# A change to a kernel

A Trainium2 kernel in raw Bass. Each change is traced through the code before it is run; then its result is given, and at the end why.

## The inputs

From the reference program:

~~~python
kernel_name = 'mk_dlrm_tower_d1_rec_r8_702ea5'
~~~

The reference program's inputs, by name, type and shape:

~~~text
r_dense_x: float32 [2048, 128]
ids: int32 [2048, 26]
tbl_0: float32 [1250, 128]
tbl_1: float32 [12500, 128]
tbl_2: float32 [1250, 128]
tbl_3: float32 [125000, 128]
tbl_4: float32 [1250, 128]
tbl_5: float32 [1250, 128]
tbl_6: float32 [1000, 128]
tbl_7: float32 [1000, 128]
tbl_8: float32 [12500, 128]
tbl_9: float32 [1000, 128]
tbl_10: float32 [1000, 128]
tbl_11: float32 [1000, 128]
tbl_12: float32 [1000, 128]
tbl_13: float32 [1250, 128]
tbl_14: float32 [12500, 128]
tbl_15: float32 [1000, 128]
tbl_16: float32 [1000, 128]
tbl_17: float32 [12500, 128]
tbl_18: float32 [12500, 128]
tbl_19: float32 [1000, 128]
tbl_20: float32 [12500, 128]
tbl_21: float32 [1250, 128]
tbl_22: float32 [1000, 128]
tbl_23: float32 [1250, 128]
tbl_24: float32 [1250, 128]
tbl_25: float32 [12500, 128]
W_top1: float32 [479, 512]
b_top1: float32 [512]
W_top2: float32 [512, 256]
b_top2: float32 [256]
W_top3: float32 [256, 1]
~~~

## The kernel

This version passes the check below. Parts that the changes do not touch are left out, as marked.

~~~python
from contextlib import ExitStack
import concourse.bass as bass
from concourse import mybir
F32 = mybir.dt.float32
F32R = mybir.dt.float32r
I32 = mybir.dt.int32
I16 = mybir.dt.int16
ALU = mybir.AluOpType
ACT = mybir.ActivationFunctionType
B, D, F = 2048, 128, 26
NF = F + 1
H1, H2 = 512, 256
P = 128
TILE = P
STEP = 2 * TILE
TILES, STEPS = B // TILE, B // STEP
N1, N2 = H1 // P, H2 // P
OH_FIELDS = (6, 7, 9, 10, 11, 12, 15, 16, 19, 22)
# ... lines 19 to 29 stand in the diff
SLOT_OF = (F,) + GATHERED + OH_FIELDS
# ... lines 31 to 37 stand in the diff
GBANKS = GROUPS // BANKG
GCOLS = SM * NF
DQ, DB = 4, 3
LAST_D = DQ * DB + 1
LAST_N = NF // DB
KZ = DQ * NF + LAST_N
ROW_J = NF + LAST_D
Z_DMAS = DQ + DB
TURN_DMAS = 2 * S4
assert NF * (NF - 1) // 2 == NF * LAST_D and LAST_N * DB == NF and KZ <= P
def chunk_rows(k):
    return min(P, OH_ROWS - P * k)
def tower_kernel(nc, x, ids_g, ids_oh, gathered, oh_tables, w1_pairs, w1_dense, w2, w3, b1, b2, out):
    ctx = ExitStack()
    with ctx:
        sb = lambda name, shape, dt=F32: ctx.enter_context(nc.sbuf_tensor(name, shape, dt))
        ps = lambda name, shape: ctx.enter_context(nc.psum_tensor(name, shape, F32))
        sem = lambda name: ctx.enter_context(nc.semaphore(name))
        ident = sb("ident", [P, P])
        row_i = sb("row_i", [P, KT], I32)
        row_of = sb("row_of", [P, KT])
        tab = sb("tab", [P, NOH, 2, KT, D], F32R)
        w1_sb = sb("w1_sb", [P, 2, DB + 1, H1], F32R)
        w2_sb = sb("w2_sb", [P, 2, N1, H2], F32R)
        w3_sb = sb("w3_sb", [P, N2])
        b1_sb = sb("b1_sb", [P, N1])
# ... lines 64 to 73 stand in the diff
        xl = sb("xl", [P, STEP], F32R)
        h1 = sb("h1", [P, N1 // 2, STEP])
        h1h = sb("h1h", [P, N1, STEP], F32R)
        h1l = sb("h1l", [P, N1, STEP], F32R)
        assert N2 == N1 // 2
        h2 = h1
        y_sb = sb("y_sb", [1, STEP])
# ... lines 81 to 95 stand in the diff
        onehot_made = sem("onehot_made")
        onehot_used = sem("onehot_used")
        unit_kept = sem("unit_kept")
        quad_turned = sem("quad_turned")
        quad_kept = sem("quad_kept")
        gram_done = sem("gram_done")
        gram_kept = [sem(f"gram_kept{h}") for h in range(2)]
        turn_out = [sem(f"turn_out{u}") for u in range(2)]
        z_in = [sem(f"z_in{u}") for u in range(2)]
        z_h = sem("z_h")
        z_l = sem("z_l")
        x_h = sem("x_h")
        x_l = sem("x_l")
        w1_done = sem("w1_done")
        w1_last = sem("w1_last")
        h1_h = sem("h1_h")
        h1_l = sem("h1_l")
        w2_done = sem("w2_done")
        h2_made = sem("h2_made")
        w3_done = sem("w3_done")
        y_made = sem("y_made")
        y_out = sem("y_out")
# ... lines 118 to 125 stand in the diff
                chunks.append((n, ks))
        TAB_CHUNKS = len(chunks)
        chunks += [("w1", b) for b in range(DB + 1)] + [("w2", a) for a in range(2)]
# ... lines 129 to 135 stand in the diff
            n, ks = chunks[c]
            at = stage_of(c)
            if n == "w1":
                kz = P if ks == DB else KZ
                src = w1_dense if ks == DB else w1_pairs[:, ks, :]
                return [(src, at[0:kz, :], w1_sb[0:kz, 0, ks, :], w1_sb[0:kz, 1, ks, :])]
            if n == "w2":
                cs = slice(ks * N1 // 2, (ks + 1) * N1 // 2)
                at = at.rearrange("p (c n) -> p c n", n=H2)
                return [(w2[:, cs, :], at, w2_sb[:, 0, cs, :], w2_sb[:, 1, cs, :])]
            full = [k for k in ks if chunk_rows(k) == P]
            at = at.rearrange("p (k d) -> p k d", d=D)
            a, b = full[0], full[-1] + 1
            pieces = [(oh_tables[n][P * a:P * b, :].rearrange("(k p) d -> p k d", p=P), at[:, 0:b - a, :],
                       tab[:, n, 0, a:b, :], tab[:, n, 1, a:b, :])]
            for k in ks:
                r = chunk_rows(k)
                if r < P:
# ... lines 154 to 169 stand in the diff
            return HALF_P * (s // SM) + NF * (s % SM), s % SM
        def strip_out(u, s):
            p, c = strip_at(s)
            to = turn[u].ap().rearrange("(s i) n -> s i n", s=S4)
            own = gram[p:p + NF, c].rearrange("p j g -> p (j g)")
            return [(own, to[s, :, 0:NF * GROUPS]), (own[:, 0:LAST_D * GROUPS], to[s, :, NF * GROUPS:])]
        def z_back(u):
            row = ROW_J * GROUPS
            to = f32(zl[:, u]).rearrange("p s d g -> p s (d g)")
            return [(bass.AP(turn[u], (DB * q + 1) * GROUPS, [[row + GROUPS, NF], [NF * row, S4], [1, DB * GROUPS]]),
                     to[NF * q:NF * (q + 1), :, :]) for q in range(DQ)] + [
                    (bass.AP(turn[u], LAST_D * GROUPS + LAST_N * blk * (row + GROUPS),
# ... lines 182 to 188 stand in the diff
            return ps_g[h % 2][0:P, 0:BANKG * GCOLS].rearrange("p (g c) -> p c g", c=GCOLS)
        @block.gpsimd
        def _(pool):
            nc.gpsimd.memset(ident[:], 0.0).then_inc(consts_made, 1)
            nc.gpsimd.iota(row_i[:], pattern=[[P, KT]], base=0, channel_multiplier=1).then_inc(consts_made, 1)
# ... lines 194 to 196 left out
            def gather(tile):
# ... lines 198 to 200 left out
                for k, slots in enumerate(QUADS):
                    if tile >= 2:
                        pool.wait_ge(quad_turned, quad_at(tile - 2, k) + 1)
                    for v in slots:
                        if SLOT_OF[v] == F:
# ... lines 206 to 210 left out
            for tile in range(TILES):
                gather(tile)
        @block.sync
        def _(sp):
            def load_x(tile):
                u = tile % 2
# ... lines 217 to 227 stand in the diff
                for src, at, _, _ in chunk_parts(c):
                    sp.dma_start(at, src).then_inc(chunk_in[c % NSTAGE], 16)
            def spread(tile):
                u = tile % 2
                for h in range(2):
                    sp.wait_ge(gram_kept[h], GBANKS // 2 * (tile + 1))
                if tile >= 2:
                    sp.wait_ge(z_in[u], Z_DMAS * 16 * (tile // 2))
                for s in range(S4 // 2 if tile == TILES - 1 else S4):
                    for src, to in strip_out(u, s):
                        sp.dma_start(to, src).then_inc(turn_out[u], 16)
            def fetch_z(tile):
                u = tile % 2
# ... lines 241 to 246 stand in the diff
            def store_y(t):
                sp.wait_ge(y_made, t + 1)
                sp.dma_start(out.rearrange("b o -> o b")[:, STEP * t:STEP * (t + 1)], y_sb[:]).then_inc(y_out, 16)
            sp.dma_start(idx[:, 0, :], ids_g[:, 0, :]).then_inc(idx_in[0], 16)
            for c in range(4):
                load_chunk(c)
            sp.dma_start(idx[:, 1:, :], ids_g[:, 1:, :]).then_inc(idx_in[1], 16)
# ... lines 254 to 287 stand in the diff
            store_y(STEPS - 1)
            sp.wait_ge(y_out, 16 * STEPS)
        @block.scalar
        def _(act):
            def chunk(c):
                act.wait_ge(chunk_in[c % NSTAGE], chunk_count(c))
# ... lines 294 to 310 stand in the diff
                    act.wait_ge(turn_out[(tile - 1) % 2], TURN_DMAS * 16 * ((tile + 1) // 2))
                for h in range(1, GBANKS, 2):
                    act.wait_ge(gram_done, GBANKS * tile + h + 1)
                    nc.scalar.copy(gram_of(h), products_of(h)).then_inc(gram_kept[h % 2], 1)
            def split_z(t, u):
                act.wait_ge(z_in[u], Z_DMAS * 16 * (t + 1))
                nc.scalar.copy(zh[0:KZ, u], f32(zl[0:KZ, u])).then_inc(z_h, 1)
            def split_x(t):
                act.wait_ge(quad_kept, quad_at(2 * t + 1, 0) + 1)
                nc.scalar.copy(by_strip(xh[:]), x_of(t)).then_inc(x_h, 1)
            def layer1(t, bank):
                act.wait_ge(w1_done, 2 * t + bank + 1)
                if t and bank == 0:
                    act.wait_ge(w3_done, t)
                if 2 * t + bank:
                    act.wait_ge(h1_l, 4 * t + 2 * bank)
                for i in range(2):
                    n = 2 * bank + i
                    nc.scalar.activation(h1[:, i, :], ps_l[bank][:, i, :], ACT.Relu, bias=b1_sb[:, n:n + 1])
                    nc.scalar.activation(h1h[:, n, :], ps_l[bank][:, i, :], ACT.Relu, bias=b1_sb[:, n:n + 1]
                                         ).then_inc(h1_h, 1)
            def last_layer1(n):
                act.wait_ge(w1_last, n + 1)
                act.wait_ge(w3_done, STEPS - 1)
                act.wait_ge(h1_l, 4 * (STEPS - 1) + max(0, n - 1))
# ... lines 336 to 338 left out
            def layer2(t):
                act.wait_ge(w2_done, t + 1)
                if t:
                    act.wait_ge(w3_done, t)
# ... lines 343 to 351 stand in the diff
            nc.scalar.copy(row_of[:], row_i[:]).then_inc(consts_made, 1)
            act.wait_ge(small_in, 48)
# ... lines 354 to 426 stand in the diff
            split_x(t)
            keep_quad(b, 3)
            keep_quad(b, 4)
            split_z(t, 0)
            keep_gram(b)
            for h in range(2):
                act.wait_ge(gram_kept[h], GBANKS // 2 * TILES)
            act.wait_ge(z_in[1], Z_DMAS * 16 * (STEPS - 1))
            for s in range(S4 // 2, S4):
                for src, to in strip_out(1, s):
                    act.dma_start(to, src).then_inc(turn_out[1], 16)
            layer2(t - 1)
            act.wait_ge(w1_done, 2 * t)
            act.wait_ge(turn_out[1], TURN_DMAS * 16 * STEPS)
            for src, to in z_back(1)[DQ:]:
                act.dma_start(to, src).then_inc(z_in[1], 16)
            split_z(t, 1)
            for n in range(N1):
                last_layer1(n)
            layer2(t)
        @block.vector
        def _(dve):
            def chunk(c):
                dve.wait_ge(chunk_h, c + 1)
# ... lines 451 to 472 stand in the diff
                for h in range(0, GBANKS, 2):
                    dve.wait_ge(gram_done, GBANKS * tile + h + 1)
                    nc.vector.tensor_copy(gram_of(h), products_of(h)).then_inc(gram_kept[h % 2], 1)
            def split_z(t, u):
                dve.wait_ge(z_h, 2 * t + u + 1)
                nc.vector.tensor_tensor(zl[0:KZ, u], f32(zl[0:KZ, u]), f32(zh[0:KZ, u]), ALU.subtract
                                        ).then_inc(z_l, 1)
            def split_x(t):
                dve.wait_ge(x_h, t + 1)
                nc.vector.tensor_tensor(by_strip(xl[:]), x_of(t), by_strip(f32(xh[:])), ALU.subtract).then_inc(x_l, 1)
            def layer1(t, bank):
                for i in range(2):
                    n = 2 * bank + i
                    dve.wait_ge(h1_h, 4 * t + n + 1)
                    nc.vector.tensor_tensor(h1l[:, n, :], h1[:, i, :], f32(h1h[:, n, :]), ALU.subtract).then_inc(h1_l, 1)
            def keep_y(t):
                dve.wait_ge(w3_done, t + 1)
                if t:
                    dve.wait_ge(y_out, 16 * t)
                nc.vector.tensor_copy(y_sb[:].rearrange("p (u g s) -> p u s g", g=GROUPS, s=S4),
                                      by_strip(ps_l[1][0:1, 0, :])).then_inc(y_made, 1)
# ... lines 494 to 543 stand in the diff
            layer1(t, 1)
# ... lines 545 to 568 stand in the diff
                if m >= 2:
                    pe.wait_ge(quad_kept, m - 1)
                if k == 0:
                    pe.wait_ge(x_in[u], 16 * (tile // 2 + 1))
                n = sum(1 for v in QUADS[k] if SLOT_OF[v] != F)
                pe.wait_ge(rows_in[u][k], 16 * n * (tile // 2 + 1))
                for i, v in enumerate(QUADS[k]):
# ... lines 576 to 591 stand in the diff
            def w1_part(n, wp, blk):
                return w1_sb[0:P if blk == DB else KZ, wp, blk, P * n:P * (n + 1)]
            def z_part(vp, blk, a, b):
                if blk == DB:
                    return (xh, xl)[vp][:, TILE * a:TILE * b]
                return (zh, zl)[vp][0:KZ, a:b, :, blk, :].rearrange("p u s g -> p (u s) g")
            PRODUCTS = ((0, 0), (0, 1), (1, 0))
            def layer1(t, bank):
                if bank == 0:
                    pe.wait_ge(z_l, 2 * t + 2)
                    pe.wait_ge(x_l, t + 1)
                    if t:
                        pe.wait_ge(h2_made, t)
                elif t:
                    pe.wait_ge(y_made, t)
                for i in range(2):
                    n = 0
                    for wp, vp in PRODUCTS:
                        for blk in range(DB + 1):
                            last = nc.tensor.matmul(ps_l[bank][:, i, :], w1_part(2 * bank + i, wp, blk), z_part(vp, blk, 0, 2),
                                                    start=n == 0, stop=n == 3 * (DB + 1) - 1)
                            n += 1
                last.then_inc(w1_done, 1)
            def last_layer1():
                t = STEPS - 1
                pe.wait_ge(x_l, t + 1)
                for n in range(N1):
                    for wp, vp in PRODUCTS:
                        nc.tensor.matmul(last_bank(n), w1_part(n, wp, DB), z_part(vp, DB, 0, 2),
                                         start=(wp, vp) == (0, 0), stop=False, skip_group_check=True)
                pe.wait_ge(z_l, 2 * t + 1)
                for n in range(N1):
                    for wp, vp in PRODUCTS:
                        for blk in range(DB):
                            nc.tensor.matmul(last_bank(n)[:, 0:TILE], w1_part(n, wp, blk), z_part(vp, blk, 0, 1),
                                             start=False, stop=False, skip_group_check=True)
                pe.wait_ge(z_l, 2 * t + 2)
                for n in range(N1):
                    for wp, vp in PRODUCTS:
                        for blk in range(DB):
                            last = nc.tensor.matmul(last_bank(n)[:, TILE:STEP], w1_part(n, wp, blk),
                                                    z_part(vp, blk, 1, 2), start=False,
                                                    stop=(wp, blk) == (1, DB - 1), skip_group_check=True)
                    last.then_inc(w1_last, 1)
            def layer2(t):
                if t == STEPS - 1:
                    pe.wait_ge(h2_made, t)
                for c in range(N1):
                    pe.wait_ge(h1_l, 4 * t + c + 1)
                    for n in range(N2):
                        for i, (wp, v) in enumerate(((0, h1h), (0, h1l), (1, h1h))):
                            last = nc.tensor.matmul(ps_l[0][:, n, :], w2_sb[:, wp, c, P * n:P * (n + 1)], v[:, c, :],
                                                    start=(c, n, i) == (0, 0, 0), stop=(c, n, i) == (N1 - 1, N2 - 1, 2),
                                                    skip_group_check=True)
                last.then_inc(w2_done, 1)
            def layer3(t):
                pe.wait_ge(h2_made, t + 1)
                if t == STEPS - 1:
                    pe.wait_ge(y_made, t)
                for n in range(N2):
                    last = nc.tensor.matmul(ps_l[1][0:1, 0, :], w3_sb[:, n:n + 1], h2[:, n, :],
                                            start=n == 0, stop=n == N2 - 1)
                last.then_inc(w3_done, 1)
# ... lines 655 to 708 stand in the diff
            quad(b, 1)
            layer1(t - 1, 0)
            quad(b, 2)
            layer1(t - 1, 1)
            quad(b, 3)
            quad(b, 4)
            products(b)
            layer2(t - 1)
            layer3(t - 1)
            last_layer1()
            layer2(t)
            layer3(t)
def kernel(**inputs):
    import numpy as np
    import concourse.bacc as bacc
    from concourse.bass_utils import run_bass_kernel_spmd
# ... lines 725 to 732 stand in the diff
    row = np.zeros((NF, NF), np.int64)
    a, b = np.triu_indices(NF, k=1)
    row[a, b] = row[b, a] = np.arange(pairs)
    vec = np.array(SLOT_OF)
    laid = np.zeros((KZ, DB, H1), w1.dtype)
    for blk in range(DB):
        for q in range(DQ):
            i = np.arange(NF)
            laid[q * NF + i, blk] = w1[row[vec[i], vec[(i + DB * q + blk + 1) % NF]]]
        i = LAST_N * blk + np.arange(LAST_N)
        laid[DQ * NF:, blk] = w1[row[vec[i], vec[(i + LAST_D) % NF]]]
    arrays["w1_pairs"] = laid
    arrays["w1_dense"] = np.ascontiguousarray(w1[pairs:])
    arrays["w2"] = np.ascontiguousarray(arrays.pop("W_top2").reshape(N1, P, H2).transpose(1, 0, 2))
    arrays["w3"] = np.ascontiguousarray(arrays.pop("W_top3").reshape(N2, P).T)
    arrays["b1"] = np.ascontiguousarray(arrays.pop("b_top1").reshape(N1, P).T)
    arrays["b2"] = np.ascontiguousarray(arrays.pop("b_top2").reshape(N2, P).T)
    nc = bacc.Bacc("TRN2", target_bir_lowering=False, num_devices=1, dynamic_dma_scratch_size=8192)
    ap = {name: nc.dram_tensor(name, a.shape, mybir.dt.from_np(a.dtype), kind="ExternalInput").ap()
          for name, a in arrays.items()}
    out = nc.dram_tensor("y", (B, 1), F32, kind="ExternalOutput").ap()
    tower_kernel(nc, ap["r_dense_x"], ap["ids_g"], ap["ids_oh"], [ap[f"tbl_{f}"] for f in GATHERED],
                 [ap[f"tbl_{f}"] for f in OH_FIELDS], ap["w1_pairs"], ap["w1_dense"],
                 ap["w2"], ap["w3"], ap["b1"], ap["b2"], out)
    return run_bass_kernel_spmd(nc, [arrays], core_ids=[0]).results[0]["y"]
~~~

## The check

Each version is built for the chip and then run in the instruction-level simulator with its race detector on. The run must end, and the outputs must be finite and agree with the reference within bounds. A version can fail by a data race, a semaphore race, a deadlock, NaN or inf, wrong values, a read of memory that it has not written, or a refusal by the build. The simulator fills memory that was never written with NaN and refuses most reads of bytes that still belong to an earlier tile.

## Change 1, to the kernel above

~~~diff
--- before.py
+++ after.py
@@ -19,11 +19,10 @@
 OH_ROWS = 1000
 NOH = len(OH_FIELDS)
 KT = -(-OH_ROWS // P)
-KB = 1
-UNIT = 2
-UNITS = NOH // UNIT
-FILLS = KT // KB
+WIDE = 4 * TILE
+WIDES = B // WIDE
 BUFS = 4
+SLOTS = 5
 GATHERED = tuple(f for f in range(F) if f not in OH_FIELDS)
 NG = len(GATHERED)
 NV = NG + 1
@@ -31,7 +30,7 @@
 QF = 4
 QUADS = [range(a, min(NV, a + QF)) for a in range(0, NV, QF)]
 NQ = len(QUADS)
-assert NOH % UNIT == 0 and KT % KB == 0
+assert NOH == 2 * SLOTS
 S4, SM, HALF_P = 4, 2, 64
 GROUPS = TILE // S4
 BANKG = 8
@@ -64,10 +63,13 @@
         b2_sb = sb("b2_sb", [P, N2])
         idx = sb("idx", [P, TILES, NG], I32)
         rows = [sb(f"rows{u}", [P, NV, D]) for u in range(2)]
-        ids_b = sb("ids_b", [P, NOH, STEP], I16)
-        onehot = [sb(f"onehot{r}", [P, KB, UNIT, STEP], F32R) for r in range(BUFS)]
-        emb = [sb(f"emb{e}", [P, STEP, NF]) for e in range(2)]
+        ids_b = sb("ids_b", [P, SLOTS, WIDE], I16)
+        onehot = [sb(f"onehot{r}", [P, WIDE], F32R) for r in range(BUFS)]
+        emb = sb("emb", [P, WIDE, NF])
         gram = sb("gram", [P, SM, NF, GROUPS])
+        NSTAGE = 9
+        with nc.sbuf_tensor("stage", [P, NSTAGE, 512], F32) as stage:
+            pass
         zh = sb("zh", [P, 2, S4, DB, GROUPS], F32R)
         zl = sb("zl", [P, 2, S4, DB, GROUPS], F32R)
         xh = sb("xh", [P, STEP], F32R)
@@ -81,15 +83,15 @@
         turn = [nc.dram_tensor(f"turn{u}", (S4 * NF, ROW_J * GROUPS), F32) for u in range(2)]
         ps_t = [ps(f"ps_t{i}", [P, QF, TILE]) for i in range(2)]
         ps_g = [ps(f"ps_g{i}", [P, 512]) for i in range(2)]
-        ps_o = [ps(f"ps_o{i}", [P, UNIT, STEP]) for i in range(2)]
+        ps_o = [ps(f"ps_o{i}", [P, WIDE]) for i in range(2)]
         ps_l = [ps(f"ps_l{i}", [P, 2, STEP]) for i in range(2)]
         consts_made = sem("consts_made")
         small_in = sem("small_in")
         idx_in = [sem(f"idx_in{i}") for i in range(2)]
-        ids_in = [sem(f"ids_in{o}") for o in range(UNITS)]
+        ids_in = [sem(f"ids_in{o}") for o in range(SLOTS)]
         x_in = [sem(f"x_in{u}") for u in range(2)]
         rows_in = [[sem(f"rows_in{u}_{k}") for k in range(NQ)] for u in range(2)]
-        chunk_in = [sem(f"chunk_in{r}") for r in range(13)]
+        chunk_in = [sem(f"chunk_in{r}") for r in range(NSTAGE)]
         chunk_h = sem("chunk_h")
         chunk_l = sem("chunk_l")
         gram_zeroed = sem("gram_zeroed")
@@ -118,8 +120,6 @@
         block = ctx.enter_context(nc.Block())
         f32 = lambda ap: ap.bitcast(F32)
         x_t = x.rearrange("(t p) d -> t p d", p=TILE)
-        stage = emb[1][:].rearrange("p a b -> p (a b)")
-        NSTAGE = 13
         chunks = []
         for n in range(NOH):
             for ks in (range(0, KT // 2), range(KT // 2, KT)):
@@ -129,7 +129,7 @@
         NCHUNKS = len(chunks)
         LOADS = [sum(1 for k in ks if chunk_rows(k) < P) + 1 if n not in ("w1", "w2") else 1 for n, ks in chunks]
         def stage_of(c):
-            return stage[:, 512 * (c % NSTAGE):512 * (c % NSTAGE + 1)]
+            return stage[:, c % NSTAGE, :]
         def chunk_count(c):
             return 16 * sum(LOADS[b] for b in range(c + 1) if b % NSTAGE == c % NSTAGE)
         def chunk_parts(c):
@@ -154,16 +154,17 @@
                     pieces.append((oh_tables[n][P * k:P * k + r, :], at[0:r, k - a, :],
                                    tab[0:r, n, 0, k, :], tab[0:r, n, 1, k, :]))
             return pieces
-        def unit_at(t, o):
-            return t * UNITS + o
-        def fill_at(t, o, h):
-            return (t * UNITS + o) * FILLS + h
+        def unit_at(w, o):
+            return w * NOH + o
+        def fill_at(w, o, k):
+            return (w * NOH + o) * KT + k
         def quad_at(tile, k):
             return tile * NQ + k
-        def by_vector(e, a, b, c0, c1):
-            return emb[e][:, c0:c1, a:b]
+        def at_tile(tile):
+            return TILE * (tile % (WIDE // TILE))
         def x_of(t):
-            return emb[t % 2][:].rearrange("p (u g s) f -> p u s g f", u=2, s=S4)[:, :, :, :, 0]
+            at = at_tile(2 * t)
+            return emb[:, at:at + STEP, :].rearrange("p (u g s) f -> p u s g f", u=2, s=S4)[:, :, :, :, 0]
         def by_strip(ap):
             return ap.rearrange("p (u s g) -> p u s g", s=S4, g=GROUPS)
         def strip_at(s):
@@ -182,7 +183,8 @@
                              [[row + GROUPS, LAST_N], [NF * row, S4], [1, GROUPS]]),
                      f32(zl[DQ * NF:KZ, u, :, blk, :])) for blk in range(DB)]
         def last_bank(n):
-            return (ps_o[0], ps_o[1], ps_t[0], ps_t[1])[n][:].rearrange("p a b -> p (a b)")[:, 0:STEP]
+            return (ps_o[0][:], ps_o[1][:], ps_t[0][:, 0:2, :].rearrange("p a b -> p (a b)"),
+                    ps_t[1][:, 0:2, :].rearrange("p a b -> p (a b)"))[n][:, 0:STEP]
         def gram_of(h):
             return gram[0:P].rearrange("p s j g -> p (s j) g")[:, :, BANKG * h:BANKG * (h + 1)]
         def products_of(h):
@@ -217,11 +219,12 @@
                 if tile >= 2:
                     sp.wait_ge(quad_turned, quad_at(tile - 2, 0) + 1)
                 sp.dma_start(rows[u][:, 0, :], x_t[tile]).then_inc(x_in[u], 16)
-            def load_ids(t, o):
-                if t:
-                    sp.wait_ge(onehot_made, fill_at(t - 1, o, FILLS - 1) + 1)
-                fs = slice(UNIT * o, UNIT * (o + 1))
-                sp.dma_start(ids_b[:, fs, :], ids_oh[t, fs, :].partition_broadcast(P)).then_inc(ids_in[o], 16)
+            def load_ids(w, o):
+                n = unit_at(w, o)
+                if n >= SLOTS:
+                    sp.wait_ge(onehot_made, KT * (n - SLOTS + 1))
+                sp.dma_start(ids_b[:, n % SLOTS, :], ids_oh[o, WIDE * w:WIDE * (w + 1)].partition_broadcast(P)
+                             ).then_inc(ids_in[n % SLOTS], 16)
             def load_chunk(c):
                 if c >= NSTAGE:
                     sp.wait_ge(chunk_l, c - NSTAGE + 1)
@@ -241,6 +244,8 @@
                 t = tile // 2
                 if t:
                     sp.wait_ge(w1_done, 2 * t)
+                else:
+                    sp.wait_ge(chunk_l, NCHUNKS)
                 sp.wait_ge(turn_out[u], TURN_DMAS * 16 * (tile // 2 + 1))
                 for src, to in z_back(u)[:DQ] if tile == TILES - 1 else z_back(u):
                     sp.dma_start(to, src).then_inc(z_in[u], 16)
@@ -254,34 +259,47 @@
             load_x(0)
             for c in range(4, NCHUNKS):
                 load_chunk(c)
-                if c == 12:
+                if c == 10:
                     load_x(1)
+                if c >= 12 and c % 2 == 0 and c < 12 + 2 * SLOTS:
+                    load_ids(0, SLOTS + (c - 12) // 2)
             load_x(2)
-            for o in range(UNITS):
-                load_ids(1, o)
+            load_x(3)
             spread(0)
             fetch_z(0)
-            load_x(3)
-            for o in range(UNITS):
-                load_ids(2, o)
-            for t in range(1, STEPS):
-                spread(2 * t - 1)
-                fetch_z(2 * t - 1)
-                if t + 1 < STEPS:
-                    load_x(2 * t + 2)
-                if t + 2 < STEPS:
-                    load_ids(t + 2, 0)
-                    load_ids(t + 2, 1)
-                    load_ids(t + 2, 2)
-                spread(2 * t)
-                fetch_z(2 * t)
-                if t + 1 < STEPS:
-                    load_x(2 * t + 3)
-                if t + 2 < STEPS:
-                    load_ids(t + 2, 3)
-                    load_ids(t + 2, 4)
-                if t + 1 < STEPS:
-                    store_y(t - 1)
+            spread(1)
+            fetch_z(1)
+            for o in range(SLOTS):
+                load_ids(1, o)
+            load_x(4)
+            spread(2)
+            load_x(5)
+            fetch_z(2)
+            for w in range(1, WIDES):
+                a = 4 * w
+                spread(a - 1)
+                load_ids(w, SLOTS)
+                fetch_z(a - 1)
+                load_ids(w, SLOTS + 1)
+                load_x(a + 2)
+                store_y(2 * w - 2)
+                load_ids(w, SLOTS + 2)
+                load_ids(w, SLOTS + 3)
+                load_x(a + 3)
+                load_ids(w, SLOTS + 4)
+                spread(a)
+                fetch_z(a)
+                spread(a + 1)
+                fetch_z(a + 1)
+                store_y(2 * w - 1)
+                if w + 1 < WIDES:
+                    for o in range(SLOTS):
+                        load_ids(w + 1, o)
+                    load_x(a + 4)
+                spread(a + 2)
+                if w + 1 < WIDES:
+                    load_x(a + 5)
+                fetch_z(a + 2)
             spread(TILES - 1)
             fetch_z(TILES - 1)
             store_y(STEPS - 2)
@@ -294,17 +312,16 @@
                 for _, at, hi, _ in chunk_parts(c):
                     last = nc.scalar.copy(hi, at)
                 last.then_inc(chunk_h, 1)
-            def keep_unit(t, o):
-                n = unit_at(t, o)
-                act.wait_ge(onehot_used, fill_at(t, o, FILLS - 1) + 1)
-                a = NV + UNIT * o
-                nc.scalar.copy(by_vector(t % 2, a, a + UNIT, 0, STEP), ps_o[n % 2][:].rearrange("p f b -> p b f")).then_inc(unit_kept, 1)
+            def keep_unit(w, o):
+                n = unit_at(w, o)
+                act.wait_ge(onehot_used, KT * (n + 1))
+                nc.scalar.copy(emb[:, :, NV + o], ps_o[n % 2][:]).then_inc(unit_kept, 1)
             def keep_quad(tile, k):
                 m = quad_at(tile, k)
                 a, b = QUADS[k][0], QUADS[k][-1] + 1
-                cols = TILE * (tile % 2)
+                cols = slice(at_tile(tile), at_tile(tile) + TILE)
                 act.wait_ge(quad_turned, m + 1)
-                nc.scalar.copy(by_vector(tile // 2 % 2, a, b, cols, cols + TILE), ps_t[m % 2][:, 0:b - a, :].rearrange("p f b -> p b f")
+                nc.scalar.copy(emb[:, cols, a:b], ps_t[m % 2][:, 0:b - a, :].rearrange("p f b -> p b f")
                                ).then_inc(quad_kept, 1)
             def keep_gram(tile):
                 if tile:
@@ -343,9 +360,8 @@
                 for n in range(N2):
                     last = nc.scalar.activation(h2[:, n, :], ps_l[0][:, n, :], ACT.Relu, bias=b2_sb[:, n:n + 1])
                 last.then_inc(h2_made, 1)
-            for o in range(UNITS):
-                fs = slice(UNIT * o, UNIT * (o + 1))
-                act.dma_start(ids_b[:, fs, :], ids_oh[0, fs, :].partition_broadcast(P)).then_inc(ids_in[o], 16)
+            for o in range(SLOTS):
+                act.dma_start(ids_b[:, o, :], ids_oh[o, 0:WIDE].partition_broadcast(P)).then_inc(ids_in[o], 16)
             for dst, src in ((b1_sb, b1), (b2_sb, b2), (w3_sb, w3)):
                 act.dma_start(dst[:], src).then_inc(small_in, 16)
             act.wait_ge(consts_made, 2)
@@ -354,73 +370,118 @@
             def chunks_to(a, b):
                 for c in range(a, b):
                     chunk(c)
-            chunks_to(0, 4)
+            def first_half(w):
+                a, b = 4 * w, 4 * w + 1
+                keep_unit(w, 0)
+                keep_unit(w, 1)
+                keep_quad(a, 0)
+                keep_unit(w, 2)
+                keep_quad(a, 1)
+                keep_unit(w, 3)
+                split_z(2 * w - 1, 1)
+                keep_quad(a, 2)
+                keep_unit(w, 4)
+                keep_quad(a, 3)
+                keep_unit(w, 5)
+                keep_quad(a, 4)
+                keep_unit(w, 6)
+                keep_quad(b, 0)
+                keep_unit(w, 7)
+                keep_quad(b, 1)
+                keep_unit(w, 8)
+                keep_quad(b, 2)
+                keep_unit(w, 9)
+                keep_gram(a)
+                keep_quad(b, 3)
+                keep_quad(b, 4)
+                layer1(2 * w - 1, 0)
+                layer1(2 * w - 1, 1)
+                split_x(2 * w)
+                keep_gram(b)
+                layer2(2 * w - 1)
+            chunks_to(0, 6)
+            keep_unit(0, 0)
             keep_quad(0, 0)
-            chunks_to(4, 6)
-            keep_unit(0, 0)
             chunks_to(6, 8)
+            keep_unit(0, 1)
             keep_quad(0, 1)
-            chunks_to(8, 11)
-            keep_unit(0, 1)
+            chunks_to(8, 10)
+            keep_unit(0, 2)
             keep_quad(0, 2)
-            chunks_to(11, 15)
-            keep_unit(0, 2)
+            chunks_to(10, 12)
+            keep_unit(0, 3)
             keep_quad(0, 3)
             keep_quad(0, 4)
-            chunks_to(15, 19)
+            chunks_to(12, 14)
+            keep_unit(0, 4)
+            chunks_to(14, 16)
+            keep_unit(0, 5)
             keep_quad(1, 0)
-            keep_unit(0, 3)
-            chunks_to(19, NCHUNKS)
-            keep_unit(0, 4)
+            chunks_to(16, 18)
+            keep_unit(0, 6)
+            keep_quad(1, 1)
+            chunks_to(18, 20)
+            keep_unit(0, 7)
+            keep_quad(1, 2)
+            chunks_to(20, 23)
+            keep_unit(0, 8)
+            keep_quad(1, 3)
+            chunks_to(23, NCHUNKS)
+            keep_unit(0, 9)
+            keep_quad(1, 4)
+            act.wait_ge(chunk_l, NCHUNKS)
             split_x(0)
             keep_gram(0)
-            keep_quad(1, 1)
-            act.wait_ge(chunk_l, NCHUNKS)
-            keep_unit(1, 0)
-            keep_quad(1, 2)
-            keep_unit(1, 1)
-            keep_quad(1, 3)
-            keep_unit(1, 2)
-            keep_quad(1, 4)
-            keep_unit(1, 3)
+            keep_quad(2, 0)
+            keep_quad(2, 1)
+            keep_gram(1)
+            keep_quad(2, 2)
             split_z(0, 0)
-            keep_unit(1, 4)
-            keep_gram(1)
-            for t in range(1, STEPS - 1):
-                a, b = 2 * t, 2 * t + 1
-                keep_quad(a, 0)
-                keep_unit(t + 1, 0)
-                keep_quad(a, 1)
-                keep_unit(t + 1, 1)
-                keep_quad(a, 2)
-                split_z(t - 1, 1)
-                keep_unit(t + 1, 2)
-                keep_quad(a, 3)
-                keep_quad(a, 4)
-                layer1(t - 1, 0)
-                keep_gram(a)
-                keep_quad(b, 0)
-                layer1(t - 1, 1)
-                split_x(t)
-                keep_quad(b, 1)
-                keep_unit(t + 1, 3)
-                keep_quad(b, 2)
-                layer2(t - 1)
-                keep_quad(b, 3)
-                split_z(t, 0)
-                keep_unit(t + 1, 4)
-                keep_quad(b, 4)
-                keep_gram(b)
+            keep_quad(2, 3)
+            keep_quad(2, 4)
+            keep_gram(2)
+            keep_quad(3, 0)
+            keep_quad(3, 1)
+            split_z(0, 1)
+            layer1(0, 0)
+            keep_quad(3, 2)
+            layer1(0, 1)
+            split_x(1)
+            keep_quad(3, 3)
+            layer2(0)
+            split_z(1, 0)
+            keep_quad(3, 4)
+            keep_gram(3)
+            for w in range(1, WIDES - 1):
+                first_half(w)
+                c, d = 4 * w + 2, 4 * w + 3
+                keep_quad(c, 0)
+                split_z(2 * w, 0)
+                for k in range(1, NQ):
+                    keep_quad(c, k)
+                keep_gram(c)
+                keep_quad(d, 0)
+                split_z(2 * w, 1)
+                layer1(2 * w, 0)
+                keep_quad(d, 1)
+                layer1(2 * w, 1)
+                split_x(2 * w + 1)
+                keep_quad(d, 2)
+                keep_quad(d, 3)
+                layer2(2 * w)
+                split_z(2 * w + 1, 0)
+                keep_quad(d, 4)
+                keep_gram(d)
+            first_half(WIDES - 1)
             t, a, b = STEPS - 1, TILES - 2, TILES - 1
             keep_quad(a, 0)
-            keep_quad(a, 1)
-            split_z(t - 1, 1)
-            keep_quad(a, 2)
-            keep_quad(a, 3)
-            keep_quad(a, 4)
+            split_z(t - 1, 0)
+            for k in range(1, NQ):
+                keep_quad(a, k)
             keep_gram(a)
             keep_quad(b, 0)
             keep_quad(b, 1)
+            split_z(t - 1, 1)
             layer1(t - 1, 0)
             keep_quad(b, 2)
             layer1(t - 1, 1)
@@ -451,22 +512,19 @@
                 for _, at, hi, lo in chunk_parts(c):
                     last = nc.vector.tensor_tensor(lo, at, f32(hi), ALU.subtract)
                 last.then_inc(chunk_l, 1)
-            def make(t, o, h):
-                n = fill_at(t, o, h)
-                if h == 0:
-                    dve.wait_ge(ids_in[o], 16 * t + 16)
+            def make(w, o, k):
+                n = fill_at(w, o, k)
+                u = unit_at(w, o)
+                if k == 0:
+                    dve.wait_ge(ids_in[u % SLOTS], 16 * (u // SLOTS + 1))
                 if n >= BUFS:
                     dve.wait_ge(onehot_used, n - BUFS + 1)
-                for i in range(KB):
-                    k = KB * h + i
-                    r = chunk_rows(k)
-                    last = nc.vector.tensor_scalar(onehot[n % BUFS][0:r, i], ids_b[0:r, UNIT * o:UNIT * (o + 1), :],
-                                                   row_of[0:r, k:k + 1], None, ALU.is_equal)
-                last.then_inc(onehot_made, 1)
-            def makes(t, first, end):
-                if t < STEPS:
-                    for n in range(first, end):
-                        make(t, n // FILLS, n % FILLS)
+                r = chunk_rows(k)
+                nc.vector.tensor_scalar(onehot[n % BUFS][0:r, :], ids_b[0:r, u % SLOTS, :], row_of[0:r, k:k + 1],
+                                        None, ALU.is_equal).then_inc(onehot_made, 1)
+            def makes(w, first, end):
+                for n in range(first, end):
+                    make(w, n // KT, n % KT)
             def keep_gram(tile):
                 if tile:
                     dve.wait_ge(turn_out[(tile - 1) % 2], TURN_DMAS * 16 * ((tile + 1) // 2))
@@ -494,50 +552,52 @@
             for i in range(2):
                 nc.vector.memset(ps_g[i][:], 0.0).then_inc(gram_zeroed, 1)
             dve.wait_ge(consts_made, 4)
-            per = TAB_CHUNKS // UNITS
+            ALL = NOH * KT
             makes(0, 0, BUFS)
-            for c in range(per):
+            chunk(0)
+            chunk(1)
+            for c in range(2, TAB_CHUNKS):
                 chunk(c)
-            for o in range(1, UNITS):
-                for c in range(per * o, per * (o + 1)):
-                    chunk(c)
-                    n = FILLS * (o - 1) + BUFS + FILLS // per * (c - per * o)
-                    makes(0, n, n + FILLS // per)
-            makes(0, FILLS * (UNITS - 1) + BUFS, FILLS * UNITS)
+                makes(0, KT // 2 * (c - 1), KT // 2 * c)
+            makes(0, ALL - BUFS, ALL)
             for c in range(TAB_CHUNKS, NCHUNKS):
                 chunk(c)
-            makes(1, 0, BUFS)
             split_x(0)
             keep_gram(0)
-            makes(1, BUFS, 4 * FILLS)
+            keep_gram(1)
             split_z(0, 0)
-            makes(1, 4 * FILLS, UNITS * FILLS)
-            makes(2, 0, BUFS)
-            keep_gram(1)
-            for t in range(1, STEPS - 1):
-                a, b = 2 * t, 2 * t + 1
-                makes(t + 1, BUFS, 2 * FILLS + 2)
-                split_z(t - 1, 1)
-                makes(t + 1, 2 * FILLS + 2, 3 * FILLS + BUFS)
-                layer1(t - 1, 0)
+            keep_gram(2)
+            split_z(0, 1)
+            layer1(0, 0)
+            layer1(0, 1)
+            split_x(1)
+            split_z(1, 0)
+            makes(1, 0, BUFS)
+            keep_gram(3)
+            for w in range(1, WIDES):
+                a = 4 * w
+                makes(w, BUFS, 2 * BUFS)
+                keep_y(2 * w - 2)
+                makes(w, 2 * BUFS, 5 * BUFS)
+                split_z(2 * w - 1, 1)
+                makes(w, 5 * BUFS, ALL)
                 keep_gram(a)
-                makes(t + 1, 3 * FILLS + BUFS, 3 * FILLS + BUFS + 2)
-                layer1(t - 1, 1)
-                split_x(t)
-                makes(t + 1, 3 * FILLS + BUFS + 2, 4 * FILLS + BUFS)
-                split_z(t, 0)
-                makes(t + 1, 4 * FILLS + BUFS, UNITS * FILLS)
-                makes(t + 2, 0, BUFS)
-                keep_y(t - 1)
-                keep_gram(b)
-            t, a, b = STEPS - 1, TILES - 2, TILES - 1
-            split_z(t - 1, 1)
-            keep_gram(a)
-            layer1(t - 1, 0)
-            layer1(t - 1, 1)
-            split_x(t)
-            split_z(t, 0)
-            keep_gram(b)
+                layer1(2 * w - 1, 0)
+                layer1(2 * w - 1, 1)
+                split_x(2 * w)
+                keep_gram(a + 1)
+                split_z(2 * w, 0)
+                keep_y(2 * w - 1)
+                keep_gram(a + 2)
+                split_z(2 * w, 1)
+                layer1(2 * w, 0)
+                layer1(2 * w, 1)
+                split_x(2 * w + 1)
+                split_z(2 * w + 1, 0)
+                if w + 1 < WIDES:
+                    makes(w + 1, 0, BUFS)
+                keep_gram(a + 3)
+            t = STEPS - 1
             keep_y(t - 1)
             split_z(t, 1)
             layer1(t, 0)
@@ -545,24 +605,19 @@
             keep_y(t)
         @block.tensor
         def _(pe):
-            def unit(t, o):
-                n = unit_at(t, o)
+            def unit(w, o):
+                n = unit_at(w, o)
                 if n >= 2:
                     pe.wait_ge(unit_kept, n - 1)
-                if t == 0:
-                    pe.wait_ge(chunk_l, 2 * UNIT * (o + 1))
-                for h in range(FILLS):
-                    m = fill_at(t, o, h)
+                if w == 0:
+                    pe.wait_ge(chunk_l, 2 * (o + 1))
+                for k in range(KT):
+                    m = fill_at(w, o, k)
+                    r = chunk_rows(k)
                     pe.wait_ge(onehot_made, m + 1)
-                    for i in range(KB):
-                        k = KB * h + i
-                        r = chunk_rows(k)
-                        for j in range(UNIT):
-                            for part in range(2):
-                                last = nc.tensor.matmul(
-                                    ps_o[n % 2][:, j, :], tab[0:r, UNIT * o + j, part, k, :],
-                                    onehot[m % BUFS][0:r, i, j, :], start=(k, j, part) == (0, 0, 0),
-                                    stop=(k, j, part) == (KT - 1, UNIT - 1, 1), skip_group_check=True)
+                    for part in range(2):
+                        last = nc.tensor.matmul(ps_o[n % 2][:], tab[0:r, o, part, k, :], onehot[m % BUFS][0:r, :],
+                                                start=(k, part) == (0, 0), stop=(k, part) == (KT - 1, 1))
                     last.then_inc(onehot_used, 1)
             def quad(tile, k):
                 u, m = tile % 2, quad_at(tile, k)
@@ -576,16 +631,15 @@
                     last = nc.tensor.transpose(ps_t[m % 2][:, i, :], rows[u][:, v, :], ident[:])
                 last.then_inc(quad_turned, 1)
             def products(tile):
-                t, cols = tile // 2, TILE * (tile % 2)
                 pe.wait_ge(quad_kept, quad_at(tile, NQ - 1) + 1)
-                pe.wait_ge(unit_kept, unit_at(t, UNITS - 1) + 1)
+                pe.wait_ge(unit_kept, unit_at(tile // 4, NOH - 1) + 1)
                 for h in range(GBANKS):
                     if tile or h >= 2:
                         pe.wait_ge(gram_kept[h % 2], (GBANKS * tile + h) // 2)
                     for g in range(BANKG):
-                        b = cols + S4 * (BANKG * h + g)
+                        b = at_tile(tile) + S4 * (BANKG * h + g)
                         for q in range(S4 // SM):
-                            v = emb[t % 2][:, b + SM * q:b + SM * (q + 1), :].rearrange("p b f -> p (b f)")
+                            v = emb[:, b + SM * q:b + SM * (q + 1), :].rearrange("p b f -> p (b f)")
                             last = nc.tensor.matmul(ps_g[h % 2][HALF_P * q:HALF_P * q + GCOLS, GCOLS * g:GCOLS * (g + 1)],
                                                     v, v, start=True, stop=True)
                     last.then_inc(gram_done, 1)
@@ -655,54 +709,95 @@
             pe.wait_ge(consts_made, 4)
             pe.wait_ge(gram_zeroed, 2)
             pe.wait_ge(small_in, 48)
+            def first_half(w):
+                a, b = 4 * w, 4 * w + 1
+                unit(w, 0)
+                unit(w, 1)
+                quad(a, 0)
+                unit(w, 2)
+                quad(a, 1)
+                unit(w, 3)
+                quad(a, 2)
+                unit(w, 4)
+                quad(a, 3)
+                unit(w, 5)
+                quad(a, 4)
+                unit(w, 6)
+                quad(b, 0)
+                unit(w, 7)
+                quad(b, 1)
+                unit(w, 8)
+                quad(b, 2)
+                unit(w, 9)
+                products(a)
+                quad(b, 3)
+                quad(b, 4)
+                layer1(2 * w - 1, 0)
+                layer1(2 * w - 1, 1)
+                products(b)
+                layer2(2 * w - 1)
+            unit(0, 0)
             quad(0, 0)
-            unit(0, 0)
+            unit(0, 1)
             quad(0, 1)
-            unit(0, 1)
+            unit(0, 2)
             quad(0, 2)
-            unit(0, 2)
+            unit(0, 3)
             quad(0, 3)
             quad(0, 4)
+            unit(0, 4)
+            unit(0, 5)
             quad(1, 0)
-            unit(0, 3)
-            unit(0, 4)
+            unit(0, 6)
+            quad(1, 1)
+            unit(0, 7)
+            quad(1, 2)
+            unit(0, 8)
+            quad(1, 3)
+            unit(0, 9)
+            quad(1, 4)
             products(0)
-            quad(1, 1)
-            unit(1, 0)
-            quad(1, 2)
-            unit(1, 1)
-            quad(1, 3)
-            unit(1, 2)
-            quad(1, 4)
-            unit(1, 3)
-            unit(1, 4)
+            quad(2, 0)
+            quad(2, 1)
             products(1)
+            quad(2, 2)
+            quad(2, 3)
+            quad(2, 4)
+            products(2)
+            quad(3, 0)
+            quad(3, 1)
             pe.wait_ge(chunk_l, NCHUNKS)
-            for t in range(1, STEPS - 1):
-                a, b = 2 * t, 2 * t + 1
-                quad(a, 0)
-                unit(t + 1, 0)
-                quad(a, 1)
-                unit(t + 1, 1)
-                quad(a, 2)
-                unit(t + 1, 2)
-                quad(a, 3)
-                quad(a, 4)
-                layer1(t - 1, 0)
-                products(a)
-                quad(b, 0)
-                layer1(t - 1, 1)
-                quad(b, 1)
-                unit(t + 1, 3)
-                quad(b, 2)
-                layer2(t - 1)
-                quad(b, 3)
-                unit(t + 1, 4)
-                quad(b, 4)
-                layer3(t - 1)
-                products(b)
+            layer1(0, 0)
+            quad(3, 2)
+            layer1(0, 1)
+            quad(3, 3)
+            layer2(0)
+            quad(3, 4)
+            products(3)
+            layer3(0)
+            for w in range(1, WIDES - 1):
+                first_half(w)
+                c, d = 4 * w + 2, 4 * w + 3
+                quad(c, 0)
+                layer3(2 * w - 1)
+                for k in range(1, NQ):
+                    quad(c, k)
+                products(c)
+                quad(d, 0)
+                layer1(2 * w, 0)
+                quad(d, 1)
+                layer1(2 * w, 1)
+                quad(d, 2)
+                quad(d, 3)
+                layer2(2 * w)
+                quad(d, 4)
+                products(d)
+                layer3(2 * w)
+            first_half(WIDES - 1)
             t, a, b = STEPS - 1, TILES - 2, TILES - 1
-            for k in range(NQ):
+            quad(a, 0)
+            layer3(t - 2)
+            for k in range(1, NQ):
                 quad(a, k)
             products(a)
             quad(b, 0)
@@ -725,8 +820,7 @@
     arrays = {name: np.ascontiguousarray(a) for name, a in inputs.items()}
     ids = arrays.pop("ids")
     assert ids.dtype == np.int32 and max(OH_ROWS, 1) < 1 << 15
-    low = ids.view(np.int16).reshape(B, F, 2)[:, list(OH_FIELDS), 0]
-    arrays["ids_oh"] = np.ascontiguousarray(low.reshape(STEPS, STEP, NOH).transpose(0, 2, 1))
+    arrays["ids_oh"] = np.ascontiguousarray(ids.view(np.int16).reshape(B, F, 2)[:, list(OH_FIELDS), 0].T)
     arrays["ids_g"] = np.ascontiguousarray(ids[:, list(GATHERED)].reshape(TILES, P, NG).transpose(1, 0, 2))
     w1 = arrays.pop("W_top1")
     pairs = NF * (NF - 1) // 2
~~~

### Trace

1. Hunks in order.
   - Constants: KB, UNIT, UNITS and FILLS go. WIDE=512, WIDES=4 and SLOTS=5 come in. KT=8, BUFS=4.
   - SBUF: `ids_b`, `onehot` and `emb` are reshaped. A scoped `stage` is freed before `zh`.
   - PSUM and semaphores: `ps_o` is flat, `ids_in` has 5 entries, `chunk_in` has 9.
   - Helpers: `stage_of`, `unit_at`, `fill_at`, `at_tile`, `x_of`, `last_bank`.
   - SP: `load_ids` per unit, `fetch_z` waits on `chunk_l`, new order.
   - ACT: `keep_unit`, `keep_quad`, new order with `first_half`.
   - DVE: `make`, `makes`, new order.
   - PE: `unit`, `products`, new order.
   - Host: `ids_oh` becomes (NOH, B).

2. Space. The main tensors sum as follows: 512 + 64 + 81920 + 16384 + 8192 + 32 + 1024 + 17408 + 5120 + 8192 + 55296 + 6912 = 201056. Adding zh..h1l (18432) and y_sb (1024) gives 220512 bytes. The limit is about 221,000 (roughly 229376 − 8192). `ids_b`, `onehot` and `emb` keep their old byte counts (5120, 8192, 55296), so the total equals that of the passing version. `stage` is 9·2048 = 18432 bytes, exactly zh 3072 + zl 3072 + xh 1024 + xl 1024 + h1 2048 + h1h 4096 + h1l 4096. It fits.

3. Does anything write zh..h1l while `stage` is live? The DMA into zl waits `sp.wait_ge(chunk_l, NCHUNKS)`. ACT waits the same before `split_x(0)`. DVE's `split_x(0)` follows its own last chunk and waits `x_h`. h1 is written by ACT later. The overlay is ordered.

4. Operands. `ps_o` is 512 fp32, one bank. The matmul streams 512 columns, the allowed maximum. `tensor_scalar` reads int16 [r,512] with a [r,1] fp32 scalar. `emb[:, :, NV + o]` is [128,512] against `ps_o` [128,512]. Host: `ids_oh[o, WIDE*w:...]` matches the transposed array. These are legal.

5. `ids_b` slots. Unit n uses slot n%5, and its load waits `onehot_made` ≥ 8(n−4), so unit n−5 is fully made. DVE waits 16(n//5+1). Unit 5 waits for made 8, and its DVE wait is `ids_in[0]` ≥ 32. One load at a time is in flight per semaphore.

6. Prologue progress. DVE makes fills 0..3, then chunks 0 and 1. For each c it then runs chunk(c) and fills 4(c−1)..4c−1. At c=8 ACT must have passed `keep_unit(0,1)`, which needs used 16; made 16 is reached at c=4. At c=14 ACT must have passed `keep_unit(0,4)`, needing used 40; made 40 comes at c=10. At c=20 it needs `keep_unit(0,7)`, used 64, made at c=16. SP's `load_ids(0,5)` after chunk 12 needs made 8, reached at c=2. The prologue runs.

7. `emb` is now single. Can `keep_unit(1,0)` overwrite what products(3) reads? ACT's `keep_gram(3)` waits `gram_done` 16, which is all of products(3). Column 0 of tiles 2 and 3 is read by DVE `split_x(1)`. ACT's `layer1(1,1)` waits `h1_l` 6, and this comes before `keep_quad(6,0)`. Those reads are closed.

8. PE `layer2(0)` writes ps_l[0]. Does it follow ACT's reads in `layer1(0,0)`? Its first wait is `h1_l` ≥ 1, which proves only the n=0 activations. The preceding `quad(3,3)` is m=18 and waits `quad_kept` 17, meaning through (3,1), which ACT issues before its `layer1(0,0)`. `layer1(0,1)` on PE waits on nothing at t=0. So the matmul at (c=0, n=1) into ps_l[0][:,1,:] is not ordered after ACT's n=1 activations reading it. The old order had `keep_quad(3,0)` after ACT `layer1(0,0)` and `quad(3,2)` before `layer2(0)`, which supplied the order. The Trainium skill's PSUM page says that a TensorE write and a ScalarE read on one bank and quadrant at once collide. Timing favours ACT here: PE has 24 matmuls of layer1(0,1) and a quad to run while ACT finishes about two activations. This race is possible but not certain to overlap.

9. Entering w=1 on DVE. After `split_z(1, 0)` come `makes(1, 0, BUFS)` (fills 80..83), `keep_gram(3)`, `makes(w, BUFS, 2 * BUFS)` (84..87), `keep_y(0)`, `makes(w, 2 * BUFS, 5 * BUFS)` (88..99), then `split_z(2 * w - 1, 1)`. With BUFS=4, `onehot_made` stands at 80+20 = 100. Can 88..99 be made? Fill 99 needs `onehot_used` 96, that is unit 11 complete. PE `unit(1,1)` is n=11 and needs `unit_kept` 10, which `keep_unit(0,9)` gives. Yes.

10. What does `split_z(1,1)` on DVE wait for? `dve.wait_ge(z_h, 2 * t + u + 1)` = 4. `z_h` is raised only by ACT's `split_z`. ACT has run (0,0), (0,1) and (1,0), so the count is 3. The fourth is inside `first_half(1)`, after `keep_unit(w, 0)`, `keep_unit(w, 1)`, `keep_quad(a, 0)`, `keep_unit(w, 2)`, `keep_quad(a, 1)` and `keep_unit(w, 3)`.

11. Does ACT get that far? `keep_unit(1,0)` has n=10 and needs `onehot_used` 88; `keep_unit(1,1)` needs 96. Both are met with 100 made. `keep_unit(1,2)` has n=12 and `act.wait_ge(onehot_used, KT * (n + 1))` = 104. PE's `unit(1,2)` uses fills 96..103 and stops at `pe.wait_ge(onehot_made, 101)` for fill 100. Only DVE raises `onehot_made`, and its next `makes(w, 5 * BUFS, ALL)` stands behind the `z_h` wait. The cycle is DVE on z_h 4, ACT on onehot_used 104, PE on onehot_made 101. No other engine raises any of the three, and no schedule avoids it.

12. Remaining places. SP's `load_ids(1,5..9)` wait for made 88..120; they come after the same stall and add nothing. `last_bank` over ps_o follows `products`' `unit_kept` 40, so it is ordered. `first_half`'s `layer2` follows products(b), whose h=3 waits on ACT's `keep_gram(b)`, which stands after both `layer1` calls. In the second half, `quad(d,3)` waits for `keep_quad(d,1)`, issued after ACT's `layer1(2w,0)`. Only the prologue has the gap of step 8.

13. Ranking. Step 8 is an ordering gap that a strict detector could name earlier, but its accesses probably do not meet in time. Steps 9 to 11 give a three-engine cycle at w=1 that holds on every schedule. The forecast is a hang.

Verdict before the run: it deadlocks (chance of passing: 3 in 100).

### Result

The version failed with a data race.

~~~text
PsumBankConflict: PSUM bank conflict (core 0): PE WRITE(ps_l0) and the earlier Activation READ(ps_l0) both use PSUM bank 6, partitions 0-31, and nothing orders them: the earlier instruction is Activation instruction #85 and engine PE is only synchronized with Activation instructions through #83.
Prior Instruction I-1537 : ACT Activation out=[dt.float32r@h1h_set+256:[[1024, 128], [1, 256]]] in=[dt.float32@ps_l0_set+256:[[512, 128], [1, 256]], dt.float32@b1_sb_set+1:[[4, 128], [1, 1]], 1, 0] func=ActivationFunctionType.Relu  update:S[h1_h]++1
Current Instruction I-3565 :  PE Matmult wait:S[h1_l]>=1 out=[dt.float32@ps_l0_set:[[512, 128], [1, 256]]] in=[dt.float32r@h1h_set:[[1024, 128], [1, 256]], dt.float32r@w2_sb_set:[[2048, 128], [1, 128]]] start_tensor_calc=True stop_tensor_calc=False tile_size=(128, 128) tile_position=(0, 0) 
~~~

## Trying a fix

Step 8 found this: the PE write is `layer2(0)`'s first matmul, after `h1_l` ≥ 1; Activation #85 is the n=1 read of bank 6, and #83 ends n=0. `layer2` must await n=1. Steps 9 to 11's cycle needs 32 fills per w before `split_z`.

~~~diff
--- before.py
+++ after.py
@@ -579,7 +579,7 @@
                 makes(w, BUFS, 2 * BUFS)
                 keep_y(2 * w - 2)
-                makes(w, 2 * BUFS, 5 * BUFS)
+                makes(w, 2 * BUFS, 4 * KT)
                 split_z(2 * w - 1, 1)
-                makes(w, 5 * BUFS, ALL)
+                makes(w, 4 * KT, ALL)
                 keep_gram(a)
                 layer1(2 * w - 1, 0)
@@ -692,5 +692,5 @@
                     pe.wait_ge(h2_made, t)
                 for c in range(N1):
-                    pe.wait_ge(h1_l, 4 * t + c + 1)
+                    pe.wait_ge(h1_l, 4 * t + max(c, 1) + 1)
                     for n in range(N2):
                         for i, (wp, v) in enumerate(((0, h1h), (0, h1l), (1, h1h))):
~~~

`h1_l` ≥ 4t+2 follows `h1_h` 4t+2, hence #85 and every read of `ps_l[0]`. Making 32 fills lets ACT pass `keep_unit(w, 3)` and reach its `split_z`; fill 31 needs only 28 uses, which PE reaches once `keep_unit(w, 1)` is done. `load_ids(w, 5)` needs 8 fills, so `fetch_z` is not held. No space is added. The remaining risk is a later ordering fault that this early stop hid. Chance of passing: 85 in 100.

The patched version passed the check.

The pass confirms the wait in `layer2`; the patched version was not run on a chip. Only t=0 needs it. At t = STEPS−1 it over-orders: `last_layer1` on PE writes `last_bank(n)`, not `ps_l[0]`, so the c=0 matmuls need only `h1_l` ≥ 4t+1. At t = 2 and 4 it also adds a wait for DVE's n=1 subtraction, although the reads of `ps_l[0]` were already ordered there. The change is kept whole. The recount supports 32 fills as the least with ACT's order kept, though no run tested `makes` alone.

## Why change 1 failed

The rule comes from the message: a PE write and an ACT read of one PSUM bank and partitions need an order, and separate columns do not replace it. Before the change, chains ahead of `layer2` supplied it, among them `products(a)` through ACT's `keep_gram(a)`, and `quad(b, 2)` through `keep_quad(b, 0)`.

The Trainium skill's PSUM page says simultaneous access raises `PSUM_COLLISION`. Nothing printed guarantees separation, so overlap on a chip is open (not run).

The trace in hindsight. Step 8 found the fault, and step 13 misranked it: "its accesses probably do not meet in time". That weighed timing, while the check reports "nothing orders them". PE reaches `layer2(0)` in the prologue, before `first_half(1)`, so the race had to rank first.

Step 8 named the (c=0, n=1) matmul into `ps_l[0][:,1,:]`, which is indeed unordered. The rule goes by bank, so the n=0 matmul into the other half conflicts first. Its count of "a quad" is one short: `quad(3,2)` and `quad(3,3)` both stand between `layer1(0,0)` and `layer2(0)` on PE.

The cycle of steps 9 to 11 recounts correctly, but the first run stopped before it, so no run showed it. The patched version lacks it: `makes(w, 2 * BUFS, 4 * KT)` raises made to 112 at w=1, which is what `keep_unit(1, 3)` needs used before ACT's `split_z(1, 1)`. Step 12 erred on SP: of its `load_ids(1,5..9)` waits, 88 and 96 are met with 100 made, and only those from 104 on would meet the stall; the cycle is unchanged.

To carry over. When a reordering moves an engine's PSUM reads past the step another engine waited on, recheck every write by another engine to that bank in the same 32-partition quadrant, columns apart included, for a semaphore chain from the last read. Rank an unordered pair by where it stands in the program, not by likely overlap.
